# A change to a kernel

A Trainium2 kernel in Tile for eight cores. Each change is traced through the code before it is run; then its result is given, and at the end why.

## The inputs

From the reference program:

~~~python
kernel_name = 'mk_conv_seq_d1_conv_nhwc192_r4_ff4c45'
~~~

The reference program's inputs, by name, type and shape, before any split over the cores:

~~~text
x: bfloat16 [16, 56, 56, 48]
L0_conv_norm1_g: bfloat16 [48]
L0_conv_norm1_b: bfloat16 [48]
L0_conv_qkv_w: bfloat16 [48, 144]
L0_conv_qkv_b: bfloat16 [144]
L0_conv_rpb_table: bfloat16 [169, 6]
L0_conv_proj_w: bfloat16 [48, 48]
L0_conv_proj_b: bfloat16 [48]
L0_conv_norm2_g: bfloat16 [48]
L0_conv_norm2_b: bfloat16 [48]
L0_conv_fc1_w: bfloat16 [48, 192]
L0_conv_fc1_b: bfloat16 [192]
L0_conv_fc2_w: bfloat16 [192, 48]
L0_conv_fc2_b: bfloat16 [48]
~~~

## The kernel

This version passes the check below.

~~~python
from contextlib import ExitStack
import ml_dtypes
import numpy as np
import concourse.bass as bass
import concourse.tile as tile
from concourse import mybir
from concourse.kernels.custom_comms.operand import get_peer_info
from concourse.libnrt import PhysicalAddress, logical_to_physical_core_id
BF = mybir.dt.bfloat16
F32 = mybir.dt.float32
OP = mybir.AluOpType
AF = mybir.ActivationFunctionType
AX = mybir.AxisListType
ET = mybir.EngineType
SCALE = 8 ** -0.5
EPS = 1e-5
NCH = 4
NK = 3
def input_shard_spec():
    return {"x": (("core_a", "core_b", "hbm"), None, None, None)}
def _constants():
    c = {}
    c["ident"] = np.eye(128)
    bm = np.zeros((128, 96))
    bm[0:48, 0:48] = 1
    bm[48:96, 48:96] = 1
    c["bm"] = bm
    id1 = np.zeros((128, 112))
    id1[0:112, 0:112] = np.eye(112)
    id1[112, :] = 1
    c["id1"] = id1
    mk = np.zeros((128, 3, 49))
    for kp in range(49):
        k = 48 - kp
        kj, ki = divmod(k, 7)
        for q in range(49):
            qj, qi = divmod(q, 7)
            r = (ki >= 4) != (qi >= 4)
            cc = (kj >= 4) != (qj >= 4)
            mk[kp, 0, q] = -100.0 if r else 0
            mk[kp, 1, q] = -100.0 if cc else 0
            mk[kp, 2, q] = -100.0 if (r or cc) else 0
    c["mask"] = mk.reshape(128, 147)
    ones = np.zeros((128, 6, 32))
    for h in range(6):
        ones[0:49, h, h] = 1
        ones[64:113, h, 6 + h] = 1
    ones[0:49, 0, 12:] = 1
    c["ones"] = ones.reshape(128, 192)
    rep = np.zeros((128, 128))
    for col in range(96):
        rep[96 + col // 48 * 6 + col % 48 // 8, col] = 1
    c["rep"] = rep
    off, cols, parts = {}, 0, []
    for n, a in c.items():
        off[n] = (cols, a.shape[1])
        cols += a.shape[1]
        parts.append(a)
    k6 = np.zeros((128, 128))
    for k in range(49):
        k6[48 - k, k] = 1
        k6[48 - k, 64 + k] = 1
    bf = ml_dtypes.bfloat16
    return np.concatenate(parts, 1).astype(bf), off, np.tile(k6, (1, 48)).astype(bf)
def _pieces(ch):
    out = []
    for h in range(2):
        c0 = (h * 28 + ch * 7 + 3) % 56
        segs = [(0, c0, 7)] if c0 + 7 <= 56 else [(0, c0, 56 - c0), (56 - c0, 0, 7 - (56 - c0))]
        for t0, cc, n in segs:
            out.append((h * 56, 53, 3, t0, cc, n))
            out.append((h * 56 + 53, 3, 0, t0, cc, n))
    return out
def kernel(tc, ins, outs):
    nc = tc.nc
    out = outs[0]
    x_d = ins["x"]
    g = {k[len("L0_conv_"):]: v for k, v in ins.items() if k != "x"}
    cst_np, off, k6_np = _constants()
    cst_d = nc.inline_tensor(cst_np, name="cst")
    k6_d = nc.inline_tensor(k6_np, name="k6c")
    V, S, P, T = nc.vector, nc.scalar, nc.gpsimd, nc.tensor
    def dap(t, offset, ap):
        full = t[tuple(slice(None) for _ in t.shape)]
        return bass.AP(tensor=full.tensor, offset=offset, ap=ap)
    def after(inst, prev, why):
        tc.add_manual_dep(inst.ins, prev.ins.name, mybir.DependencyInfo(mybir.DependencyClass.NoSync, mybir.DependencyReason.DATA), reason=why)
    with ExitStack() as es:
        cp = es.enter_context(tc.sbuf_pool(name="cp", bufs=1))
        wk = es.enter_context(tc.sbuf_pool(name="wk", bufs=2))
        ps_s = es.enter_context(tc.psum_pool(name="ps_s", bufs=2))
        ps_a = es.enter_context(tc.psum_pool(name="ps_a", bufs=1))
        ps_g = es.enter_context(tc.psum_pool(name="ps_g", bufs=3))
        xall = cp.tile([112, 2, 28, 48], BF, name="xall")
        def load_x(eng, t0, n, h):
            c0 = (h * 28 + t0 + 3) % 56
            for p0, np_, r0 in ((h * 56, 53, 3), (h * 56 + 53, 3, 0)):
                eng.dma_start(
                    out=xall[p0 : p0 + np_, :, t0 : t0 + n, :],
                    in_=x_d[:, r0 : r0 + np_, c0 : c0 + n, :].rearrange("b r t c -> r b t c"),
                )
        S.preload_act_table_set("natural_log_exp_and_others")
        load_x(nc.sync, 0, 7, 0)
        load_x(nc.scalar, 0, 7, 1)
        cst = cp.tile([128, cst_np.shape[1]], BF, name="cst_s")
        nc.scalar.dma_start(out=cst[:], in_=cst_d[:, :])
        C = {n: cst[:, o : o + w] for n, (o, w) in off.items()}
        qkvw = cp.tile([96, 144], BF, name="qkvw")
        nc.sync.dma_start(out=qkvw[:], in_=dap(g["qkv_w"], 0, [[0, 2], [144, 48], [1, 144]]))
        vrow = cp.tile([1, 736], BF, name="vrow")
        vo = {}
        vpos = 0
        def vload(eng, name, n, src):
            nonlocal vpos
            vo[name] = vrow[0:1, vpos : vpos + n]
            eng.dma_start(out=vo[name], in_=src)
            vpos += n
        vload(nc.gpsimd, "n1g", 96, dap(g["norm1_g"], 0, [[0, 2], [1, 48]]))
        vload(nc.gpsimd, "n1b", 96, dap(g["norm1_b"], 0, [[0, 2], [1, 48]]))
        vload(nc.gpsimd, "qb", 48, g["qkv_b"][0:48].unsqueeze(0))
        K6 = [cp.tile([128, 6, 8, 128], BF, name=f"k6_{i}") for i in range(NK)]
        def k6_init(eng, i):
            eng.dma_start(out=K6[i][:].rearrange("p h w c -> p (h w c)"), in_=k6_d[:, :])
        rpb = cp.tile([49, 7, 42], BF, name="rpb")
        for kj in range(7):
            eng = (nc.sync, nc.scalar)[kj % 2]
            eng.dma_start(out=rpb[7 * kj : 7 * kj + 7, :, :], in_=dap(g["rpb_table"], 6 * kj, [[78, 7], [78, 7], [1, 42]]))
        k6_init(nc.sync, 0)
        load_x(nc.scalar, 7, 21, 0)
        load_x(nc.scalar, 7, 18, 1)
        load_x(nc.scalar, 25, 3, 1)
        k6_init(nc.sync, 1)
        projw = cp.tile([96, 48], BF, name="projw")
        fc1w = cp.tile([96, 192], BF, name="fc1w")
        fc2w = cp.tile([128, 2, 48], BF, name="fc2w")
        X1 = [cp.tile([113, 7, 2, 48], BF, name=f"x1_{ch}") for ch in range(NCH)]
        def late_loads():
            k6_init(nc.sync, 2)
            vload(nc.sync, "vb", 48, g["qkv_b"][96:144].unsqueeze(0))
            vload(nc.sync, "pb", 48, g["proj_b"][:].unsqueeze(0))
            vload(nc.sync, "n2g", 96, dap(g["norm2_g"], 0, [[0, 2], [1, 48]]))
            vload(nc.sync, "n2b", 48, g["norm2_b"][:].unsqueeze(0))
            vload(nc.sync, "f1", 128, g["fc1_b"][0:128].unsqueeze(0))
            vload(nc.sync, "f1b", 128, dap(g["fc1_b"], 128, [[0, 2], [1, 64]]))
            nc.sync.dma_start(out=projw[:], in_=dap(g["proj_w"], 0, [[0, 2], [48, 48], [1, 48]]))
            nc.sync.dma_start(out=fc1w[:], in_=dap(g["fc1_w"], 0, [[0, 2], [192, 48], [1, 192]]))
            nc.sync.dma_start(out=fc2w[:, 0, :], in_=g["fc2_w"][0:128, :])
            nc.sync.dma_start(out=fc2w[:, 1, :], in_=dap(g["fc2_w"], 128 * 48, [[0, 2], [48, 64], [1, 48]]))
            for ch in range(NCH):
                nc.sync.dma_start(out=X1[ch][112:113, :, :, :].rearrange("p t b c -> p (t b) c"), in_=dap(g["fc2_b"], 0, [[0, 1], [0, 14], [1, 48]]))
        es.enter_context(tc.manual_schedule(engines={ET.PE, ET.Activation, ET.DVE}))
        one = cp.tile([1, 1], BF, name="one")
        V.memset(one[:], 1.0)
        mhalf = cp.tile([112, 14], F32, name="mhalf")
        V.memset(mhalf[:], -0.5)
        scal = cp.tile([96, 2], F32, name="scal")
        chk = cp.tile([128, 16], F32, name="chk")
        V.memset(chk[:], 0.0)
        U32 = mybir.dt.uint32
        Q6, Q6f, VB, Z2 = [], [], [], []
        for i in range(2):
            Z2.append(cp.tile([96, 8, 2, 64], BF, name=f"z2_{i}"))
        for i in range(3):
            VB.append(cp.tile([128, 8, 6, 128], BF, name=f"vb_{i}"))
        for i in range(3):
            Q6f.append(cp.tile([128, 2352], BF, name=f"q6_{i}"))
            Q6.append(Q6f[i][:].rearrange("p (h w k) -> p h w k", h=6, w=8))
        P.memset(Q6f[0][64:128, :].bitcast(U32), 0)
        P.memset(VB[0][:].bitcast(U32), 0)
        for i in range(2):
            P.memset(Z2[i][:].bitcast(U32), 0)
        RST = []
        for i in range(2):
            rst = cp.tile([128, 392], BF, name=f"rst{i}")
            P.memset(rst[0:96, :].bitcast(U32), 0)
            RST.append(rst)
        P.memset(Q6f[1][64:128, :].bitcast(U32), 0)
        P.memset(VB[1][:].bitcast(U32), 0)
        P.memset(Q6f[2][64:128, :].bitcast(U32), 0)
        P.memset(VB[2][:].bitcast(U32), 0)
        OT = []
        for ch in range(NCH):
            ot = cp.tile([128, 784], BF, name=f"ot_{ch}")
            P.memset(ot[96:128, :], 1.0)
            OT.append(ot)
        bm3 = C["bm"][0:96, :].rearrange("p (a c) -> p a c", a=2)
        def stats(src, shape, sq_eng, act_rstd):
            sh = list(shape)
            n = int(np.prod(sh[1:]))
            names = "abcd"[: len(sh) - 1]
            flat = lambda ap: ap.rearrange(f"p {' '.join(names)} -> p ({' '.join(names)})") if len(sh) > 2 else ap
            r2 = wk.tile(sh + [2], BF, name="r2", tag=f"r2{n}", bufs=3)
            sq = wk.tile(sh + [48], F32, name="sq", tag=f"sq{n}", bufs=1)
            if sq_eng == "act":
                S.activation(out=sq[:], in_=src, func=AF.Square)
            else:
                P.tensor_tensor(out=sq[:], in0=src, in1=src, op=OP.mult)
            s1 = wk.tile(sh, F32, name="s1", tag=f"s1{n}")
            s2 = wk.tile(sh, F32, name="s2", tag=f"s2{n}")
            V.tensor_reduce(out=s1[:], in_=src, axis=AX.X, op=OP.add)
            yield r2
            V.tensor_reduce(out=s2[:], in_=sq[:], axis=AX.X, op=OP.add)
            mm = wk.tile(sh, F32, name="mm", tag=f"mm{n}")
            V.tensor_tensor(out=mm[:], in0=s1[:], in1=s1[:], op=OP.mult)
            V.scalar_tensor_tensor(out=mm[:], in0=s2[:], scalar=48.0, in1=mm[:], op0=OP.mult, op1=OP.subtract)
            V.tensor_scalar(out=mm[:], in0=mm[:], scalar1=0.0, scalar2=EPS * 2304, op0=OP.max, op1=OP.add)
            yield r2
            rs = wk.tile(sh, F32, name="rs", tag=f"rs{n}")
            r2v = r2[:].rearrange(f"p {' '.join(names)} e -> p ({' '.join(names)}) e")
            if act_rstd:
                S.activation(out=flat(rs[:]), in_=flat(mm[:]), func=AF.Ln, scale=1.0 / 2304)
                S.activation(out=r2v, in_=flat(rs[:]).unsqueeze(2).to_broadcast([sh[0], n, 2]), func=AF.Exp, scale=-0.5)
            else:
                P.tensor_tensor(out=flat(rs[:]), in0=flat(mm[:]), in1=mhalf[:, 0:n], op=OP.pow)
                V.tensor_scalar(out=r2v, in0=flat(rs[:]).unsqueeze(2).to_broadcast([sh[0], n, 2]), scalar1=48.0, scalar2=None, op0=OP.mult)
            yield r2
        def xslice(c0, n):
            return xall[:, :, 7 * c0 : 7 * (c0 + n), :]
        r2s = {}
        st0 = stats(xslice(0, 1), [112, 2, 7], "act", True)
        colf = cp.tile([96, 4], F32, name="colf")
        colb = cp.tile([96, 4], BF, name="colb")
        pc = ps_g.tile([128, 512], F32, name="pc", tag="g")
        T.matmul(pc[0:96, 0:1], vo["n1g"], one[:], start=True, stop=True)
        T.matmul(pc[0:96, 1:2], vo["n1b"], one[:], start=True, stop=True)
        V.tensor_copy(out=colf[:, 0:2], in_=pc[0:96, 0:2])
        V.tensor_copy(out=colb[:, 0:2], in_=colf[:, 0:2])
        r2s[0] = (next(st0), 0)
        V.tensor_copy(out=scal[:], in_=C["bm"][0:96, 0:96].rearrange("p (a c) -> p a c", a=2)[:, :, 0])
        wraw = cp.tile([96, 2, 2, 48], BF, name="wraw")
        for a in range(2):
            V.tensor_tensor(
                out=wraw[:, :, a, :].rearrange("p m (d h) -> p m d h", h=6),
                in0=qkvw[:, 0:96].rearrange("p (m h d) -> p m d h", m=2, h=6),
                in1=bm3[:, a, :].rearrange("p (d h) -> p d h", h=6).unsqueeze(1).to_broadcast([96, 2, 8, 6]),
                op=OP.mult,
            )
        wg = cp.tile([96, 240], BF, name="wg")
        V.tensor_scalar(out=wg[:, 0:192], in0=wraw[:].rearrange("p m a c -> p (m a c)"), scalar1=colf[:, 0:1], scalar2=None, op0=OP.mult)
        V.tensor_scalar(out=wg[:, 192:240], in0=qkvw[:, 96:144], scalar1=colf[:, 0:1], scalar2=None, op0=OP.mult)
        next(st0)
        next(st0)
        qbr = cp.tile([1, 2, 8, 6], BF, name="qbr")
        V.tensor_copy(out=qbr[:], in_=vo["qb"].rearrange("p (h d) -> p d h", h=6).unsqueeze(1).to_broadcast([1, 2, 8, 6]))
        pw = ps_g.tile([128, 512], F32, name="pw", tag="g")
        T.matmul(pw[0:96, 0:240], C["bm"][0:96, :], wg[:], start=True, stop=True)
        T.matmul(pw[0:96, 256:257], wraw[:, 0].rearrange("p a c -> p (a c)"), colb[:, 1:2], start=True, stop=False)
        T.matmul(pw[0:96, 256:257], qbr[:].rearrange("p a d h -> p (a d h)"), one[:], start=False, stop=True)
        wc = cp.tile([96, 240], BF, name="wc")
        bqs = cp.tile([96, 1], F32, name="bqs")
        wq, wk_, wv = wc[:, 0:96], wc[:, 96:192], wc[:, 192:240]
        def early2():
            V.scalar_tensor_tensor(out=wc[:], in0=pw[0:96, 0:240], scalar=-1.0 / 48, in1=wg[:], op0=OP.mult, op1=OP.add)
            V.tensor_scalar(out=bqs[:], in0=pw[0:96, 256:257], scalar1=SCALE, scalar2=None, op0=OP.mult)
        bias = cp.tile([49, 4, 6, 49], BF, name="bias")
        def bias_init():
            V.tensor_copy(out=bias[:, 0].rearrange("p h (j i) -> p h j i", j=7), in_=rpb[:].rearrange("p i (j h) -> p h j i", h=6))
            for m in range(3):
                mk = C["mask"][0:49, m * 49 : m * 49 + 49]
                V.tensor_tensor(out=bias[:, m + 1], in0=bias[:, 0], in1=mk.unsqueeze(1).to_broadcast([49, 6, 49]), op=OP.add)
        def q6_init(i, v0, cpy):
            cpy(out=Q6[i][0:49, :, 0:7, :], in_=bias[:, v0].unsqueeze(2).to_broadcast([49, 6, 7, 49]))
            cpy(out=Q6[i][0:49, :, 7, :], in_=bias[:, v0 + 1])
        def vb_init(i):
            V.tensor_copy(out=VB[i][:, :, :, 96:128], in_=C["ones"].rearrange("p (h c) -> p h c", h=6).unsqueeze(1).to_broadcast([128, 8, 6, 32]))
        def setup_late():
            pc = ps_g.tile([128, 512], F32, name="pc2", tag="g")
            T.matmul(pc[0:96, 0:1], vo["n2g"], one[:], start=True, stop=True)
            T.matmul(pc[0:48, 1:2], vo["n2b"], one[:], start=True, stop=True)
            T.matmul(pc[0:48, 2:3], qkvw[0:48, 96:144], colb[0:48, 1:2], start=True, stop=False)
            T.matmul(pc[0:48, 2:3], vo["vb"], one[:], start=False, stop=True)
            V.tensor_copy(out=colf[:, 2:3], in_=pc[0:96, 0:1])
            V.tensor_copy(out=colb[0:48, 2:4], in_=pc[0:48, 1:3])
            wp2 = cp.tile([128, 2, 48], BF, name="wp2")
            V.memset(wp2[:], 0.0)
            V.tensor_tensor(out=wp2[0:96], in0=projw[:].unsqueeze(1).to_broadcast([96, 2, 48]), in1=bm3, op=OP.mult)
            wg1 = cp.tile([96, 192], BF, name="wg1")
            V.tensor_scalar(out=wg1[:], in0=fc1w[:], scalar1=colf[:, 2:3], scalar2=None, op0=OP.mult)
            hi = cp.tile([48, 2, 64], BF, name="hi")
            V.tensor_copy(out=hi[:], in_=fc1w[0:48, 128:192].unsqueeze(1).to_broadcast([48, 2, 64]))
            p2 = ps_g.tile([128, 512], F32, name="p2", tag="g")
            T.matmul(p2[96:97, 0:48], colb[0:48, 3:4], projw[0:48, :], start=True, stop=False)
            T.matmul(p2[96:97, 0:48], one[:], vo["pb"], start=False, stop=True)
            V.tensor_copy(out=wp2[96:97], in_=p2[96:97, 0:48].unsqueeze(1).to_broadcast([1, 2, 48]))
            p3 = ps_g.tile([128, 512], F32, name="p3", tag="g")
            T.matmul(p3[0:96, 0:192], C["bm"][0:96, :], wg1[:], start=True, stop=True)
            T.matmul(p3[:, 200:201], fc1w[0:48, 0:128], colb[0:48, 2:3], start=True, stop=False)
            T.matmul(p3[:, 200:201], vo["f1"], one[:], start=False, stop=True)
            T.matmul(p3[:, 201:202], hi[:].rearrange("p a c -> p (a c)"), colb[0:48, 2:3], start=True, stop=False)
            T.matmul(p3[:, 201:202], vo["f1b"], one[:], start=False, stop=True)
            wc1 = cp.tile([96, 192], BF, name="wc1")
            V.scalar_tensor_tensor(out=wc1[:], in0=p3[0:96, 0:192], scalar=-1.0 / 48, in1=wg1[:], op0=OP.mult, op1=OP.add)
            b1 = cp.tile([128, 2], F32, name="b1")
            V.tensor_copy(out=b1[:], in_=p3[:, 200:202])
            w1 = cp.tile([96, 3, 128], BF, name="w1")
            for a in range(2):
                V.tensor_scalar(out=w1[:, a, :], in0=wc1[:, 0:128], scalar1=scal[:, a : a + 1], scalar2=None, op0=OP.mult)
                V.tensor_scalar(out=w1[:, 2, a * 64 : a * 64 + 64], in0=wc1[:, 128:192], scalar1=scal[:, a : a + 1], scalar2=None, op0=OP.mult)
            w2 = cp.tile([128, 96], BF, name="w2")
            V.memset(w2[:], 0.0)
            V.tensor_copy(out=w2[0:64, 0:48], in_=fc2w[0:64, 1, :])
            V.tensor_copy(out=w2[64:128, 48:96], in_=fc2w[64:128, 1, :])
            return wp2, w1, b1, w2
        zs, zTs = {}, {}
        def prep_z(ch):
            r2, o = r2s[ch]
            z = zs[ch] = wk.tile([112, 7, 2, 48], BF, name="z")
            for b in range(2):
                V.tensor_tensor(
                    out=z[:, :, b, :].rearrange("p t (c d) -> p t c d", d=2),
                    in0=xall[:, b, 7 * ch : 7 * ch + 7, :].rearrange("p t (c d) -> p t c d", d=2),
                    in1=r2[:, b, o : o + 7].unsqueeze(2).to_broadcast([112, 7, 24, 2]),
                    op=OP.mult,
                )
        def transposes(z):
            pt = ps_g.tile([96, 7, 112], BF, name="pt", tag="g")
            for t in range(7):
                T.transpose(pt[:, t, :], z[:, t].rearrange("p b c -> p (b c)"), C["ident"][0:112, 0:112])
            return pt
        def prep_t(ch):
            pt = transposes(zs.pop(ch))
            zT = zTs[ch] = wk.tile([96, 784], BF, name="zT")
            V.tensor_copy(out=zT[:].rearrange("p (w t i) -> p t w i", w=16, t=7), in_=pt[:].rearrange("p t (w i) -> p t w i", w=16))
        def bufs(u):
            return K6[u % NK], Q6[u % 3], VB[u % 3], Z2[u % 2]
        def zt_of(u):
            return zTs[u // 2][:, u % 2 * 392 : u % 2 * 392 + 392]
        def half_k(u):
            k6 = bufs(u)[0]
            pk = ps_g.tile([96, 392], F32, name="pk", tag="g")
            T.matmul(pk[:], wk_, zt_of(u), start=True, stop=True)
            kk = wk.tile([96, 8, 49], BF, name="kk")
            V.tensor_copy(out=kk[:].rearrange("p w k -> p (w k)"), in_=pk[:])
            for a in range(2):
                nc.sync.dma_start(out=k6[49 + 8 * a : 57 + 8 * a, :, :, 64 * a : 64 * a + 49], in_=kk[48 * a : 48 * a + 48, :, :])
        def half_q(u):
            q6 = bufs(u)[1]
            pq = ps_g.tile([96, 392], F32, name="pq", tag="g")
            T.matmul(pq[:], wq, zt_of(u), start=True, stop=True)
            qq = wk.tile([96, 392], BF, name="qq")
            V.tensor_scalar(out=qq[:], in0=pq[:], scalar1=SCALE, scalar2=bqs[:, 0:1], op0=OP.mult, op1=OP.add)
            nc.sync.dma_start(out=q6[49:65, :, :, :], in_=qq[:])
        def half_z(u, dma):
            z2 = bufs(u)[3]
            zt = zt_of(u).rearrange("p (w k) -> p w k", w=8)
            for a in range(2):
                if dma:
                    nc.sync.dma_start(out=z2[48 * a : 48 * a + 48, :, a, 0:49], in_=zt[48 * a : 48 * a + 48])
                else:
                    V.tensor_scalar(out=z2[:, :, a, 0:49], in0=zt, scalar1=scal[:, a : a + 1], scalar2=None, op0=OP.mult)
        def half_v(u):
            vb, z2 = bufs(u)[2:]
            pv = ps_g.tile([128, 8, 48], F32, name="pv", tag="g")
            for w in range(8):
                T.matmul(pv[:, w, :], z2[:, w].rearrange("p a k -> p (a k)"), wv, start=True, stop=True)
            vc = wk.tile([128, 8, 6, 8], BF, name="vc")
            S.copy(out=vc[:].rearrange("p w h d -> p (w h d)"), in_=pv[:].rearrange("p w c -> p (w c)"))
            for a in range(2):
                lo = a * 64
                o = vb[lo : lo + 49].rearrange("p w h c -> p w (h c)")[:, :, a * 48 : a * 48 + 1]
                dst = bass.AP(tensor=o.tensor, offset=o.offset, ap=[list(o.ap[0]), [768, 8], [136, 6], [1, 8]])
                P.tensor_copy(out=dst, in_=vc[lo : lo + 49])
        ps, avs, osbs = {}, {}, {}
        def scores(G):
            u, gp = divmod(G, 4)
            k6, q6 = bufs(u)[:2]
            s = ps_s.tile([128, 2, 512], F32, name="s")
            for j in range(2):
                w = gp * 2 + j
                for h in range(6):
                    T.matmul(s[:, j, h * 49 : h * 49 + 49], k6[:, h, w, :], q6[:, h, w, :], start=True, stop=True)
            p = ps[G] = wk.tile([128, 2, 294], BF, name="p", tag="big", bufs=7)
            S.activation(out=p[:], in_=s[:, :, 0:294], func=AF.Exp)
        def weigh(G):
            if G < 0:
                return
            u, gp = divmod(G, 4)
            vb = bufs(u)[2]
            if gp == 0:
                avs[u] = ps_a.tile([128, 392], F32, name="av")
            p = ps.pop(G)
            for j in range(2):
                w = gp * 2 + j
                for h in range(6):
                    T.matmul(avs[u][:, w * 49 : w * 49 + 49], vb[:, w, h, :], p[:, j, h * 49 : h * 49 + 49], start=(h == 0), stop=(h == 5))
        def post1(u):
            if u < 0:
                return
            av = avs.pop(u)
            osb = osbs[u] = wk.tile([128, 392], BF, name="osb")
            rst = RST[u % 2]
            ln = wk.tile([128, 392], F32, name="ln", bufs=1)
            S.activation(out=ln[96:128, :], in_=av[96:128, :], func=AF.Ln)
            S.activation(out=rst[96:128, :], in_=ln[96:128, :], func=AF.Exp, scale=-1.0, accum_out=chk[96:128, 8 + u : 9 + u])
            S.activation(out=osb[:], in_=av[:], func=AF.Copy, accum_out=chk[:, u : u + 1])
        def post2(u):
            if u < 0:
                return
            ch, n = divmod(u, 2)
            pr = ps_g.tile([128, 392], F32, name="pr", tag="g")
            T.matmul(pr[:], C["rep"], RST[u % 2][:], start=True, stop=True)
            sh = "p (w t i) -> p w t i"
            V.tensor_tensor(
                out=OT[ch][0:96].rearrange("p (t w i) -> p w t i", t=7, w=16)[:, n * 8 : n * 8 + 8],
                in0=osbs.pop(u)[0:96].rearrange(sh, w=8, t=7),
                in1=pr[0:96].rearrange(sh, w=8, t=7),
                op=OP.mult,
            )
        hTs = {}
        def mlp_a(ch, act_rstd=True):
            wp2 = W[0]
            x1, ot = X1[ch], OT[ch]
            for t0, nt in ((0, 4), (4, 3)):
                p = ps_g.tile([112, nt, 96], F32, name="pp", tag="g")
                for t in range(nt):
                    T.matmul(p[:, t, :], ot[:, (t0 + t) * 112 : (t0 + t) * 112 + 112], wp2[:].rearrange("p a c -> p (a c)"), start=True, stop=False)
                    T.matmul(p[:, t, :], C["ident"][0:112, 0:112], xall[:, :, 7 * ch + t0 + t, :], start=False, stop=True)
                S.copy(out=x1[0:112, t0 : t0 + nt].rearrange("p t b c -> p (t b c)"), in_=p[:].rearrange("p t c -> p (t c)"))
            yield
            src = x1[0:112].rearrange("p t b c -> p (t b) c")
            st = stats(src, [112, 14], "pool", act_rstd)
            r2 = next(st)
            yield
            next(st)
            next(st)
            yield
            z = wk.tile([112, 7, 2, 48], BF, name="z")
            V.tensor_tensor(
                out=z[:].rearrange("p t b (c d) -> p (t b) c d", d=2),
                in0=src.rearrange("p g (c d) -> p g c d", d=2),
                in1=r2[:].unsqueeze(2).to_broadcast([112, 14, 24, 2]),
                op=OP.mult,
            )
            yield
            pt = transposes(z)
            hT = hTs[ch] = cp.tile([96, 784], BF, name=f"hT{ch}")
            V.tensor_copy(out=hT[:], in_=pt[:].rearrange("p t c -> p (t c)"))
            yield
        gls = {}
        def mlp_b1(ch):
            _, w1, b1, w2 = W
            for a in range(3):
                gl = gls[ch, a] = wk.tile([128, 784], BF, name="gl", tag="big", bufs=7)
                pf = ps_s.tile([128, 2, 512], F32, name="s")
                for n in range(2):
                    T.matmul(pf[:, n, 0:392], w1[:, a, :], hTs[ch][:, n * 392 : n * 392 + 392], start=True, stop=True)
                S.activation(out=gl[:].rearrange("p (n c) -> p n c", n=2), in_=pf[:, :, 0:392], func=AF.Gelu, bias=b1[:, a // 2 : a // 2 + 1])
        def mlp_b2(ch, y):
            _, w1, b1, w2 = W
            x1 = X1[ch]
            gl = [gls.pop((ch, a)) for a in range(3)]
            for t0, nt in ((0, 4), (4, 3)):
                p = ps_g.tile([112, nt, 2, 48], F32, name="py", tag="g")
                for t in range(nt):
                    c = (t0 + t) * 112
                    pf = p[:, t].rearrange("p b c -> p (b c)")
                    T.matmul(pf, C["id1"][0:113, :], x1[:, t0 + t].rearrange("p b c -> p (b c)"), start=True, stop=False)
                    T.matmul(pf, gl[2][:, c : c + 112], w2[:], start=False, stop=False)
                    T.matmul(p[:, t, 0], gl[0][:, c : c + 112], fc2w[:, 0, :], start=False, stop=False)
                    T.matmul(p[:, t, 1], gl[1][:, c : c + 112], fc2w[:, 0, :], start=False, stop=True)
                V.tensor_copy(out=y[:, :, t0 : t0 + nt, :].rearrange("p b t c -> p t b c"), in_=p[:])
        ybuf = cp.tile([112, NCH, 8, 672], BF, name="ybuf")
        cc = es.enter_context(tc.collective(replica_groups=[list(range(8))], shared_outs=[ybuf[:, :, :, :]], sems=NCH))
        def send(ch, y):
            recv = cc.sems[ch]
            for arm in tc.SwitchCoreId([ET.Pool, ET.SP], n=256):
                rank = arm.logical % 8
                base = arm.logical - rank
                dst = PhysicalAddress.from_phys(logical_to_physical_core_id(base, arm.node_id_4), node_id=arm.node_id_4)
                peer = get_peer_info(arm.pa, dst)
                cc.remote_dma(ybuf[:, ch, rank, :], y[:].rearrange("p b t c -> p (b t c)"), remote_sem=recv, pid=dst.pnc, routing_id=dst.rid, dma_engine_mask=peer.peer_dma_mask)
                if rank == 0:
                    tot = 0
                    for r in range(8):
                        pa = PhysicalAddress.from_phys(logical_to_physical_core_id(base + r, arm.node_id_4), node_id=arm.node_id_4)
                        tot += bin(get_peer_info(pa, dst).peer_dma_mask).count("1")
                    cc.wait_inc(recv, tot, acquire=[ybuf[:, ch, :, :]])
                    yv = ybuf[:, ch, :, :].rearrange("p r (b t c) -> p (r b) t c", b=2, t=7)
                    for p0, np_, r0, t0, c0, n in _pieces(ch):
                        nc.sync.dma_start(
                            out=out[:, r0 : r0 + np_, c0 : c0 + n, :].rearrange("b r t c -> r b t c"),
                            in_=yv[p0 : p0 + np_, :, t0 : t0 + n, :],
                        )
        Y = [cp.tile([112, 2, 7, 48], BF, name=f"y{ch}") for ch in range(NCH)]
        W = []
        prep_z(0)
        early2()
        bias_init()
        prep_t(0)
        q6_init(0, 0, V.tensor_copy)
        half_k(0)
        half_q(0)
        half_z(0, False)
        half_v(0)
        q6_init(1, 0, S.copy)
        vb_init(0)
        half_k(1)
        half_q(1)
        half_z(1, False)
        late_loads()
        st1 = stats(xslice(1, 1), [112, 2, 7], "act", True)
        r2s[1] = (next(st1), 0)
        half_v(1)
        next(st1)
        next(st1)
        prep_z(1)
        vb_init(1)
        q6_init(2, 0, S.copy)
        prep_t(1)
        vb_init(2)
        ma = None
        for u in range(8):
            G = 4 * u
            nxt = u + 2 < 8
            scores(G)
            weigh(G - 2)
            if nxt:
                half_k(u + 2)
                half_z(u + 2, True)
            if u % 2 == 1 and u >= 3:
                ma = mlp_a((u - 3) // 2)
                next(ma)
            elif ma:
                next(ma)
                ma = None
            scores(G + 1)
            weigh(G - 1)
            post1(u - 1)
            if u == 5:
                q6_init(1, 2, V.tensor_copy)
            if nxt:
                half_q(u + 2)
            if u in (0, 2):
                stx = stats(xslice(u // 2 + 2, 1), [112, 2, 7], "pool", True)
                r2s[u // 2 + 2] = (next(stx), 0)
            if ma:
                next(ma)
            if u in (1, 3):
                prep_z((u + 3) // 2)
            scores(G + 2)
            weigh(G)
            if u == 1:
                W.extend(setup_late())
            if u in (0, 2):
                next(stx)
                next(stx)
            if ma:
                next(ma)
            if u in (1, 3):
                prep_t((u + 3) // 2)
            scores(G + 3)
            weigh(G + 1)
            post2(u - 1)
            if nxt:
                half_v(u + 2)
            if ma:
                next(ma)
        weigh(30)
        weigh(31)
        next(ma)
        post1(7)
        post2(7)
        ma = mlp_a(3, False)
        next(ma)
        next(ma)
        mlp_b1(0)
        next(ma)
        mlp_b1(1)
        mlp_b2(0, Y[0])
        send(0, Y[0])
        next(ma)
        next(ma)
        mlp_b1(2)
        mlp_b2(1, Y[1])
        send(1, Y[1])
        mlp_b1(3)
        mlp_b2(2, Y[2])
        send(2, Y[2])
        mlp_b2(3, Y[3])
        send(3, Y[3])
~~~

## The check

Each version is built for the chip and then run in the instruction-level simulator with its race detector on. The run must end, and the outputs must be finite and agree with the reference within bounds. A version can fail by a data race, a semaphore race, a deadlock, NaN or inf, wrong values, a read of memory that it has not written, or a refusal by the build. The simulator fills memory that was never written with NaN and refuses most reads of bytes that still belong to an earlier tile. Tile gives a tile its slot at its first write; tiles of one tag take their slots in the order in which the code first writes them, while other ready work may be reordered; a deadlock over slots is found when the kernel is built.

## Change 1, to the kernel above

~~~diff
--- before.py
+++ after.py
@@ -56,7 +56,7 @@
         off[n] = (cols, a.shape[1])
         cols += a.shape[1]
         parts.append(a)
-    k6 = np.zeros((128, 128))
+    k6 = np.zeros((64, 128))
     for k in range(49):
         k6[48 - k, k] = 1
         k6[48 - k, 64 + k] = 1
@@ -103,8 +103,6 @@
         load_x(nc.sync, 0, 7, 0)
         load_x(nc.scalar, 0, 7, 1)
         cst = cp.tile([128, cst_np.shape[1]], BF, name="cst_s")
-        nc.scalar.dma_start(out=cst[:], in_=cst_d[:, :])
-        C = {n: cst[:, o : o + w] for n, (o, w) in off.items()}
         qkvw = cp.tile([96, 144], BF, name="qkvw")
         nc.sync.dma_start(out=qkvw[:], in_=dap(g["qkv_w"], 0, [[0, 2], [144, 48], [1, 144]]))
         vrow = cp.tile([1, 736], BF, name="vrow")
@@ -115,27 +113,29 @@
             vo[name] = vrow[0:1, vpos : vpos + n]
             eng.dma_start(out=vo[name], in_=src)
             vpos += n
-        vload(nc.gpsimd, "n1g", 96, dap(g["norm1_g"], 0, [[0, 2], [1, 48]]))
-        vload(nc.gpsimd, "n1b", 96, dap(g["norm1_b"], 0, [[0, 2], [1, 48]]))
-        vload(nc.gpsimd, "qb", 48, g["qkv_b"][0:48].unsqueeze(0))
-        K6 = [cp.tile([128, 6, 8, 128], BF, name=f"k6_{i}") for i in range(NK)]
+        vload(nc.scalar, "n1g", 96, dap(g["norm1_g"], 0, [[0, 2], [1, 48]]))
+        nc.scalar.dma_start(out=cst[:], in_=cst_d[:, :])
+        C = {n: cst[:, o : o + w] for n, (o, w) in off.items()}
+        vload(nc.scalar, "n1b", 96, dap(g["norm1_b"], 0, [[0, 2], [1, 48]]))
+        K6 = [cp.tile([128, 6144], BF, name=f"k6_{i}") for i in range(NK)]
         def k6_init(eng, i):
-            eng.dma_start(out=K6[i][:].rearrange("p h w c -> p (h w c)"), in_=k6_d[:, :])
+            eng.dma_start(out=K6[i][0:64, :], in_=k6_d[:, :])
         rpb = cp.tile([49, 7, 42], BF, name="rpb")
         for kj in range(7):
-            eng = (nc.sync, nc.scalar)[kj % 2]
-            eng.dma_start(out=rpb[7 * kj : 7 * kj + 7, :, :], in_=dap(g["rpb_table"], 6 * kj, [[78, 7], [78, 7], [1, 42]]))
+            nc.sync.dma_start(out=rpb[7 * kj : 7 * kj + 7, :, :], in_=dap(g["rpb_table"], 6 * kj, [[78, 7], [78, 7], [1, 42]]))
+        vload(nc.sync, "qb", 48, g["qkv_b"][0:48].unsqueeze(0))
         k6_init(nc.sync, 0)
-        load_x(nc.scalar, 7, 21, 0)
-        load_x(nc.scalar, 7, 18, 1)
-        load_x(nc.scalar, 25, 3, 1)
-        k6_init(nc.sync, 1)
+        load_x(nc.sync, 7, 7, 0)
+        load_x(nc.sync, 7, 7, 1)
         projw = cp.tile([96, 48], BF, name="projw")
         fc1w = cp.tile([96, 192], BF, name="fc1w")
         fc2w = cp.tile([128, 2, 48], BF, name="fc2w")
         X1 = [cp.tile([113, 7, 2, 48], BF, name=f"x1_{ch}") for ch in range(NCH)]
         def late_loads():
             k6_init(nc.sync, 2)
+            load_x(nc.sync, 14, 14, 0)
+            load_x(nc.sync, 14, 11, 1)
+            load_x(nc.sync, 25, 3, 1)
             vload(nc.sync, "vb", 48, g["qkv_b"][96:144].unsqueeze(0))
             vload(nc.sync, "pb", 48, g["proj_b"][:].unsqueeze(0))
             vload(nc.sync, "n2g", 96, dap(g["norm2_g"], 0, [[0, 2], [1, 48]]))
@@ -154,8 +154,11 @@
         mhalf = cp.tile([112, 14], F32, name="mhalf")
         V.memset(mhalf[:], -0.5)
         scal = cp.tile([96, 2], F32, name="scal")
-        chk = cp.tile([128, 16], F32, name="chk")
+        chk = cp.tile([128, 8], F32, name="chk")
         V.memset(chk[:], 0.0)
+        smax = cp.tile([128, 392], F32, name="smax")
+        zero = cp.tile([128, 1], F32, name="zero")
+        V.memset(zero[:], 0.0)
         U32 = mybir.dt.uint32
         Q6, Q6f, VB, Z2 = [], [], [], []
         for i in range(2):
@@ -165,26 +168,30 @@
         for i in range(3):
             Q6f.append(cp.tile([128, 2352], BF, name=f"q6_{i}"))
             Q6.append(Q6f[i][:].rearrange("p (h w k) -> p h w k", h=6, w=8))
+        S.activation(out=K6[0][64:128, :].bitcast(F32), in_=zero[64:128, :].to_broadcast([64, 3072]), func=AF.Copy)
         P.memset(Q6f[0][64:128, :].bitcast(U32), 0)
         P.memset(VB[0][:].bitcast(U32), 0)
         for i in range(2):
             P.memset(Z2[i][:].bitcast(U32), 0)
+        P.memset(K6[1][64:128, :].bitcast(U32), 0)
+        P.memset(Q6f[1][64:128, :].bitcast(U32), 0)
         RST = []
         for i in range(2):
             rst = cp.tile([128, 392], BF, name=f"rst{i}")
             P.memset(rst[0:96, :].bitcast(U32), 0)
             RST.append(rst)
-        P.memset(Q6f[1][64:128, :].bitcast(U32), 0)
         P.memset(VB[1][:].bitcast(U32), 0)
+        P.memset(K6[2][64:128, :].bitcast(U32), 0)
         P.memset(Q6f[2][64:128, :].bitcast(U32), 0)
         P.memset(VB[2][:].bitcast(U32), 0)
+        P.memset(smax[:], 0.0)
         OT = []
         for ch in range(NCH):
             ot = cp.tile([128, 784], BF, name=f"ot_{ch}")
             P.memset(ot[96:128, :], 1.0)
             OT.append(ot)
         bm3 = C["bm"][0:96, :].rearrange("p (a c) -> p a c", a=2)
-        def stats(src, shape, sq_eng, act_rstd):
+        def stats(src, shape, sq_eng, act_rstd, s1=None, s1_out=None):
             sh = list(shape)
             n = int(np.prod(sh[1:]))
             names = "abcd"[: len(sh) - 1]
@@ -195,16 +202,16 @@
                 S.activation(out=sq[:], in_=src, func=AF.Square)
             else:
                 P.tensor_tensor(out=sq[:], in0=src, in1=src, op=OP.mult)
-            s1 = wk.tile(sh, F32, name="s1", tag=f"s1{n}")
+            if s1 is None:
+                s1 = s1_out
+                V.tensor_reduce(out=s1, in_=src, axis=AX.X, op=OP.add)
+            yield r2
             s2 = wk.tile(sh, F32, name="s2", tag=f"s2{n}")
-            V.tensor_reduce(out=s1[:], in_=src, axis=AX.X, op=OP.add)
-            yield r2
             V.tensor_reduce(out=s2[:], in_=sq[:], axis=AX.X, op=OP.add)
             mm = wk.tile(sh, F32, name="mm", tag=f"mm{n}")
-            V.tensor_tensor(out=mm[:], in0=s1[:], in1=s1[:], op=OP.mult)
+            V.tensor_tensor(out=mm[:], in0=s1, in1=s1, op=OP.mult)
             V.scalar_tensor_tensor(out=mm[:], in0=s2[:], scalar=48.0, in1=mm[:], op0=OP.mult, op1=OP.subtract)
             V.tensor_scalar(out=mm[:], in0=mm[:], scalar1=0.0, scalar2=EPS * 2304, op0=OP.max, op1=OP.add)
-            yield r2
             rs = wk.tile(sh, F32, name="rs", tag=f"rs{n}")
             r2v = r2[:].rearrange(f"p {' '.join(names)} e -> p ({' '.join(names)}) e")
             if act_rstd:
@@ -214,10 +221,13 @@
                 P.tensor_tensor(out=flat(rs[:]), in0=flat(mm[:]), in1=mhalf[:, 0:n], op=OP.pow)
                 V.tensor_scalar(out=r2v, in0=flat(rs[:]).unsqueeze(2).to_broadcast([sh[0], n, 2]), scalar1=48.0, scalar2=None, op0=OP.mult)
             yield r2
+        S1X = [cp.tile([112, 2, 7], F32, name=f"s1x{ch}") for ch in range(NCH)]
+        def stats1(ch, eng):
+            return stats(xall[:, :, 7 * ch : 7 * ch + 7, :], [112, 2, 7], eng, True, s1_out=S1X[ch][:])
         def xslice(c0, n):
             return xall[:, :, 7 * c0 : 7 * (c0 + n), :]
         r2s = {}
-        st0 = stats(xslice(0, 1), [112, 2, 7], "act", True)
+        st0 = stats1(0, "act")
         colf = cp.tile([96, 4], F32, name="colf")
         colb = cp.tile([96, 4], BF, name="colb")
         pc = ps_g.tile([128, 512], F32, name="pc", tag="g")
@@ -239,7 +249,6 @@
         V.tensor_scalar(out=wg[:, 0:192], in0=wraw[:].rearrange("p m a c -> p (m a c)"), scalar1=colf[:, 0:1], scalar2=None, op0=OP.mult)
         V.tensor_scalar(out=wg[:, 192:240], in0=qkvw[:, 96:144], scalar1=colf[:, 0:1], scalar2=None, op0=OP.mult)
         next(st0)
-        next(st0)
         qbr = cp.tile([1, 2, 8, 6], BF, name="qbr")
         V.tensor_copy(out=qbr[:], in_=vo["qb"].rearrange("p (h d) -> p d h", h=6).unsqueeze(1).to_broadcast([1, 2, 8, 6]))
         pw = ps_g.tile([128, 512], F32, name="pw", tag="g")
@@ -253,16 +262,18 @@
             V.scalar_tensor_tensor(out=wc[:], in0=pw[0:96, 0:240], scalar=-1.0 / 48, in1=wg[:], op0=OP.mult, op1=OP.add)
             V.tensor_scalar(out=bqs[:], in0=pw[0:96, 256:257], scalar1=SCALE, scalar2=None, op0=OP.mult)
         bias = cp.tile([49, 4, 6, 49], BF, name="bias")
-        def bias_init():
-            V.tensor_copy(out=bias[:, 0].rearrange("p h (j i) -> p h j i", j=7), in_=rpb[:].rearrange("p i (j h) -> p h j i", h=6))
-            for m in range(3):
-                mk = C["mask"][0:49, m * 49 : m * 49 + 49]
-                V.tensor_tensor(out=bias[:, m + 1], in0=bias[:, 0], in1=mk.unsqueeze(1).to_broadcast([49, 6, 49]), op=OP.add)
+        def bias_init(v):
+            if v == 0:
+                V.tensor_copy(out=bias[:, 0].rearrange("p h (j i) -> p h j i", j=7), in_=rpb[:].rearrange("p i (j h) -> p h j i", h=6))
+            else:
+                mk = C["mask"][0:49, (v - 1) * 49 : v * 49]
+                V.tensor_tensor(out=bias[:, v], in0=bias[:, 0], in1=mk.unsqueeze(1).to_broadcast([49, 6, 49]), op=OP.add)
         def q6_init(i, v0, cpy):
             cpy(out=Q6[i][0:49, :, 0:7, :], in_=bias[:, v0].unsqueeze(2).to_broadcast([49, 6, 7, 49]))
             cpy(out=Q6[i][0:49, :, 7, :], in_=bias[:, v0 + 1])
         def vb_init(i):
             V.tensor_copy(out=VB[i][:, :, :, 96:128], in_=C["ones"].rearrange("p (h c) -> p h c", h=6).unsqueeze(1).to_broadcast([128, 8, 6, 32]))
+        W = {}
         def setup_late():
             pc = ps_g.tile([128, 512], F32, name="pc2", tag="g")
             T.matmul(pc[0:96, 0:1], vo["n2g"], one[:], start=True, stop=True)
@@ -271,36 +282,41 @@
             T.matmul(pc[0:48, 2:3], vo["vb"], one[:], start=False, stop=True)
             V.tensor_copy(out=colf[:, 2:3], in_=pc[0:96, 0:1])
             V.tensor_copy(out=colb[0:48, 2:4], in_=pc[0:48, 1:3])
-            wp2 = cp.tile([128, 2, 48], BF, name="wp2")
+            yield
+            wp2 = W["p"] = cp.tile([128, 98], BF, name="wp2")
             V.memset(wp2[:], 0.0)
-            V.tensor_tensor(out=wp2[0:96], in0=projw[:].unsqueeze(1).to_broadcast([96, 2, 48]), in1=bm3, op=OP.mult)
+            V.tensor_tensor(out=wp2[0:96, 0:96].rearrange("p (a c) -> p a c", a=2), in0=projw[:].unsqueeze(1).to_broadcast([96, 2, 48]), in1=bm3, op=OP.mult)
             wg1 = cp.tile([96, 192], BF, name="wg1")
             V.tensor_scalar(out=wg1[:], in0=fc1w[:], scalar1=colf[:, 2:3], scalar2=None, op0=OP.mult)
             hi = cp.tile([48, 2, 64], BF, name="hi")
             V.tensor_copy(out=hi[:], in_=fc1w[0:48, 128:192].unsqueeze(1).to_broadcast([48, 2, 64]))
-            p2 = ps_g.tile([128, 512], F32, name="p2", tag="g")
-            T.matmul(p2[96:97, 0:48], colb[0:48, 3:4], projw[0:48, :], start=True, stop=False)
-            T.matmul(p2[96:97, 0:48], one[:], vo["pb"], start=False, stop=True)
-            V.tensor_copy(out=wp2[96:97], in_=p2[96:97, 0:48].unsqueeze(1).to_broadcast([1, 2, 48]))
+            yield
             p3 = ps_g.tile([128, 512], F32, name="p3", tag="g")
+            T.matmul(p3[96:97, 256:304], colb[0:48, 3:4], projw[0:48, :], start=True, stop=False)
+            T.matmul(p3[96:97, 256:304], one[:], vo["pb"], start=False, stop=True)
             T.matmul(p3[0:96, 0:192], C["bm"][0:96, :], wg1[:], start=True, stop=True)
             T.matmul(p3[:, 200:201], fc1w[0:48, 0:128], colb[0:48, 2:3], start=True, stop=False)
             T.matmul(p3[:, 200:201], vo["f1"], one[:], start=False, stop=True)
             T.matmul(p3[:, 201:202], hi[:].rearrange("p a c -> p (a c)"), colb[0:48, 2:3], start=True, stop=False)
             T.matmul(p3[:, 201:202], vo["f1b"], one[:], start=False, stop=True)
+            V.tensor_copy(out=wp2[96:97, 0:96].rearrange("p (a c) -> p a c", a=2), in_=p3[96:97, 256:304].unsqueeze(1).to_broadcast([1, 2, 48]))
             wc1 = cp.tile([96, 192], BF, name="wc1")
             V.scalar_tensor_tensor(out=wc1[:], in0=p3[0:96, 0:192], scalar=-1.0 / 48, in1=wg1[:], op0=OP.mult, op1=OP.add)
-            b1 = cp.tile([128, 2], F32, name="b1")
+            b1 = W["b1"] = cp.tile([128, 2], F32, name="b1")
             V.tensor_copy(out=b1[:], in_=p3[:, 200:202])
-            w1 = cp.tile([96, 3, 128], BF, name="w1")
+            yield
+            wps = cp.tile([128, 2], F32, name="wps")
+            V.tensor_reduce(out=wps[:], in_=wp2[:, 0:96].rearrange("p (a c) -> p a c", a=2), axis=AX.X, op=OP.add)
+            V.tensor_copy(out=wp2[:, 96:98], in_=wps[:])
+            w1 = W["1"] = cp.tile([96, 3, 128], BF, name="w1")
             for a in range(2):
                 V.tensor_scalar(out=w1[:, a, :], in0=wc1[:, 0:128], scalar1=scal[:, a : a + 1], scalar2=None, op0=OP.mult)
                 V.tensor_scalar(out=w1[:, 2, a * 64 : a * 64 + 64], in0=wc1[:, 128:192], scalar1=scal[:, a : a + 1], scalar2=None, op0=OP.mult)
-            w2 = cp.tile([128, 96], BF, name="w2")
+            w2 = W["2"] = cp.tile([128, 96], BF, name="w2")
             V.memset(w2[:], 0.0)
             V.tensor_copy(out=w2[0:64, 0:48], in_=fc2w[0:64, 1, :])
             V.tensor_copy(out=w2[64:128, 48:96], in_=fc2w[64:128, 1, :])
-            return wp2, w1, b1, w2
+            yield
         zs, zTs = {}, {}
         def prep_z(ch):
             r2, o = r2s[ch]
@@ -322,7 +338,7 @@
             zT = zTs[ch] = wk.tile([96, 784], BF, name="zT")
             V.tensor_copy(out=zT[:].rearrange("p (w t i) -> p t w i", w=16, t=7), in_=pt[:].rearrange("p t (w i) -> p t w i", w=16))
         def bufs(u):
-            return K6[u % NK], Q6[u % 3], VB[u % 3], Z2[u % 2]
+            return K6[u % NK][:].rearrange("p (h w c) -> p h w c", h=6, w=8), Q6[u % 3], VB[u % 3], Z2[u % 2]
         def zt_of(u):
             return zTs[u // 2][:, u % 2 * 392 : u % 2 * 392 + 392]
         def half_k(u):
@@ -338,7 +354,7 @@
             pq = ps_g.tile([96, 392], F32, name="pq", tag="g")
             T.matmul(pq[:], wq, zt_of(u), start=True, stop=True)
             qq = wk.tile([96, 392], BF, name="qq")
-            V.tensor_scalar(out=qq[:], in0=pq[:], scalar1=SCALE, scalar2=bqs[:, 0:1], op0=OP.mult, op1=OP.add)
+            S.activation(out=qq[:], in_=pq[:], func=AF.Identity, bias=bqs[:, 0:1], scale=SCALE)
             nc.sync.dma_start(out=q6[49:65, :, :, :], in_=qq[:])
         def half_z(u, dma):
             z2 = bufs(u)[3]
@@ -391,8 +407,9 @@
             rst = RST[u % 2]
             ln = wk.tile([128, 392], F32, name="ln", bufs=1)
             S.activation(out=ln[96:128, :], in_=av[96:128, :], func=AF.Ln)
-            S.activation(out=rst[96:128, :], in_=ln[96:128, :], func=AF.Exp, scale=-1.0, accum_out=chk[96:128, 8 + u : 9 + u])
-            S.activation(out=osb[:], in_=av[:], func=AF.Copy, accum_out=chk[:, u : u + 1])
+            V.tensor_copy(out=osb[:], in_=av[:])
+            S.activation(out=rst[96:128, :], in_=ln[96:128, :], func=AF.Exp, scale=-1.0, accum_out=chk[96:128, u : u + 1])
+            P.tensor_tensor(out=smax[96:128, :], in0=smax[96:128, :], in1=osb[96:128, :], op=OP.add)
         def post2(u):
             if u < 0:
                 return
@@ -408,20 +425,25 @@
             )
         hTs = {}
         def mlp_a(ch, act_rstd=True):
-            wp2 = W[0]
+            wp2 = W["p"]
             x1, ot = X1[ch], OT[ch]
+            s1 = wk.tile([112, 14], F32, name="s1", tag="s1p")
             for t0, nt in ((0, 4), (4, 3)):
-                p = ps_g.tile([112, nt, 96], F32, name="pp", tag="g")
+                p = ps_g.tile([112, nt, 98], F32, name="pp", tag="g")
                 for t in range(nt):
-                    T.matmul(p[:, t, :], ot[:, (t0 + t) * 112 : (t0 + t) * 112 + 112], wp2[:].rearrange("p a c -> p (a c)"), start=True, stop=False)
-                    T.matmul(p[:, t, :], C["ident"][0:112, 0:112], xall[:, :, 7 * ch + t0 + t, :], start=False, stop=True)
-                S.copy(out=x1[0:112, t0 : t0 + nt].rearrange("p t b c -> p (t b c)"), in_=p[:].rearrange("p t c -> p (t c)"))
-            yield
+                    T.matmul(p[:, t, :], ot[:, (t0 + t) * 112 : (t0 + t) * 112 + 112], wp2[:], start=True, stop=False)
+                    T.matmul(p[:, t, 0:96], C["ident"][0:112, 0:112], xall[:, :, 7 * ch + t0 + t, :], start=False, stop=True)
+                S.copy(out=x1[0:112, t0 : t0 + nt].rearrange("p t b c -> p t (b c)"), in_=p[:, :, 0:96])
+                V.tensor_tensor(
+                    out=s1[:, 2 * t0 : 2 * (t0 + nt)].rearrange("p (t b) -> p t b", b=2),
+                    in0=p[:, :, 96:98],
+                    in1=S1X[ch][:, :, t0 : t0 + nt].rearrange("p b t -> p t b"),
+                    op=OP.add,
+                )
             src = x1[0:112].rearrange("p t b c -> p (t b) c")
-            st = stats(src, [112, 14], "pool", act_rstd)
+            st = stats(src, [112, 14], "pool", act_rstd, s1=s1[:])
             r2 = next(st)
             yield
-            next(st)
             next(st)
             yield
             z = wk.tile([112, 7, 2, 48], BF, name="z")
@@ -438,7 +460,7 @@
             yield
         gls = {}
         def mlp_b1(ch):
-            _, w1, b1, w2 = W
+            w1, b1, w2 = W["1"], W["b1"], W["2"]
             for a in range(3):
                 gl = gls[ch, a] = wk.tile([128, 784], BF, name="gl", tag="big", bufs=7)
                 pf = ps_s.tile([128, 2, 512], F32, name="s")
@@ -446,7 +468,7 @@
                     T.matmul(pf[:, n, 0:392], w1[:, a, :], hTs[ch][:, n * 392 : n * 392 + 392], start=True, stop=True)
                 S.activation(out=gl[:].rearrange("p (n c) -> p n c", n=2), in_=pf[:, :, 0:392], func=AF.Gelu, bias=b1[:, a // 2 : a // 2 + 1])
         def mlp_b2(ch, y):
-            _, w1, b1, w2 = W
+            w1, b1, w2 = W["1"], W["b1"], W["2"]
             x1 = X1[ch]
             gl = [gls.pop((ch, a)) for a in range(3)]
             for t0, nt in ((0, 4), (4, 3)):
@@ -482,70 +504,74 @@
                             in_=yv[p0 : p0 + np_, :, t0 : t0 + n, :],
                         )
         Y = [cp.tile([112, 2, 7, 48], BF, name=f"y{ch}") for ch in range(NCH)]
-        W = []
+        bias_init(0)
+        bias_init(1)
         prep_z(0)
         early2()
-        bias_init()
         prep_t(0)
         q6_init(0, 0, V.tensor_copy)
         half_k(0)
         half_q(0)
         half_z(0, False)
         half_v(0)
-        q6_init(1, 0, S.copy)
+        k6_init(nc.sync, 1)
         vb_init(0)
+        st1 = stats1(1, "act")
+        r2s[1] = (next(st1), 0)
+        q6_init(1, 0, V.tensor_copy)
         half_k(1)
         half_q(1)
         half_z(1, False)
+        next(st1)
+        half_v(1)
         late_loads()
-        st1 = stats(xslice(1, 1), [112, 2, 7], "act", True)
-        r2s[1] = (next(st1), 0)
-        half_v(1)
-        next(st1)
-        next(st1)
         prep_z(1)
         vb_init(1)
-        q6_init(2, 0, S.copy)
-        prep_t(1)
-        vb_init(2)
+        late = None
         ma = None
+        stx = None
         for u in range(8):
             G = 4 * u
             nxt = u + 2 < 8
             scores(G)
             weigh(G - 2)
+            if u == 0:
+                prep_t(1)
+                q6_init(2, 0, V.tensor_copy)
             if nxt:
                 half_k(u + 2)
                 half_z(u + 2, True)
+            if u in (0, 2):
+                stx = stats1(u // 2 + 2, "pool")
+                r2s[u // 2 + 2] = (next(stx), 0)
+            if u == 1:
+                next(late)
+            if ma:
+                next(ma)
+            scores(G + 1)
+            weigh(G - 1)
+            post1(u - 1)
+            if nxt:
+                half_q(u + 2)
+            if u == 0:
+                vb_init(2)
+                late = setup_late()
+                next(late)
+            if u in (1, 3):
+                prep_z((u + 3) // 2)
+            if ma:
+                next(ma)
+                ma = None
             if u % 2 == 1 and u >= 3:
                 ma = mlp_a((u - 3) // 2)
                 next(ma)
-            elif ma:
-                next(ma)
-                ma = None
-            scores(G + 1)
-            weigh(G - 1)
-            post1(u - 1)
-            if u == 5:
-                q6_init(1, 2, V.tensor_copy)
-            if nxt:
-                half_q(u + 2)
-            if u in (0, 2):
-                stx = stats(xslice(u // 2 + 2, 1), [112, 2, 7], "pool", True)
-                r2s[u // 2 + 2] = (next(stx), 0)
-            if ma:
-                next(ma)
-            if u in (1, 3):
-                prep_z((u + 3) // 2)
             scores(G + 2)
             weigh(G)
-            if u == 1:
-                W.extend(setup_late())
-            if u in (0, 2):
-                next(stx)
-                next(stx)
-            if ma:
-                next(ma)
+            if u == 0:
+                next(late)
+            if u == 4:
+                bias_init(2)
+                bias_init(3)
             if u in (1, 3):
                 prep_t((u + 3) // 2)
             scores(G + 3)
@@ -553,24 +579,30 @@
             post2(u - 1)
             if nxt:
                 half_v(u + 2)
+            if u == 0:
+                next(late)
+            if u in (0, 2):
+                next(stx)
+            if u == 4:
+                q6_init(1, 2, V.tensor_copy)
             if ma:
                 next(ma)
         weigh(30)
+        next(ma)
         weigh(31)
+        post1(7)
         next(ma)
-        post1(7)
         post2(7)
+        mlp_b1(0)
         ma = mlp_a(3, False)
         next(ma)
+        mlp_b1(1)
         next(ma)
-        mlp_b1(0)
-        next(ma)
-        mlp_b1(1)
         mlp_b2(0, Y[0])
         send(0, Y[0])
         next(ma)
+        mlp_b1(2)
         next(ma)
-        mlp_b1(2)
         mlp_b2(1, Y[1])
         send(1, Y[1])
         mlp_b1(3)
~~~

### Trace

1. Hunks in order.
 - `k6` has 64 rows. The `cst` load moves after `n1g`, `K6` becomes flat `[128, 6144]`, and `k6_init` fills rows 0:64 only.
 - `rpb`, `qb` and the `xall` loads of columns 7..27 move to sync. `xall` columns 14..27 move into `late_loads`.
 - `chk` shrinks to 8 columns. `smax` and `zero` are new. Rows 64:128 of each K6 get zero writers.
 - `stats` takes `s1`/`s1_out` and loses a yield. `S1X` tiles are new.
 - `bias_init(v)` works per variant. `setup_late` becomes a generator filling dict `W`. `wp2` gets 98 columns and p2 moves into p3.
 - `half_q` evacuates on ScalarE. `post1` copies `av` on VectorE and adds into `smax`.
 - `mlp_a` uses 98-column PSUM tiles and the `s1p` tag. The call order of the main loop changes.

2. Is every K6 byte written before the matmuls contract over 128 rows? `np.tile(k6, (1, 48))` is 64 x 6144, matching `K6[i][0:64, :]`. Rows 64:128 come from `S.activation(out=K6[0][64:128, :].bitcast(F32)...` and two Pool memsets; 6144 bf16 are 3072 fp32. `half_k` a=1 writes rows 57..64, so row 64 is zeroed earlier in code, then partly overwritten. `k6_init(nc.sync, 1)` precedes `half_k(1)`, and `late_loads` initialises K6[2] before `half_k(2)` at u=0. `zero` is memset before the ACT read. All rows are covered.

3. `xall`: does moving the loads lose a column? Columns 0:7 come at the start, then `7,7` for both halves. Late come `14,14,0`, `14,11,1` and `25,3,1`. For h=1, t0=14 gives c0=45 and 45+11=56; t0=25 gives c0=0. For h=0, c0=17 runs to 31. `stats1(1, ...)` reads 7..13 before `late_loads`, and those are loaded. `stats1(2, "pool")` runs at u=0, after it.

4. vrow offsets total 96+96+48+48+48+96+48+128+128 = 736, the tile's width. `vo["qb"]` is filled before `qbr`.

5. Generator counts. `stats` now yields twice: st0, st1 and stx each get two `next` calls, the second finishing `r2` before `prep_z`. `setup_late` yields four times: three `next(late)` at u=0 and one at u=1, while `mlp_a` first reads `W["p"]` at u=3. `mlp_a` yields four times. For ch 0 the calls are two at u=3 and two at u=4, then `ma = None`. ch 1 takes u=5 and u=6. ch 2 takes two at u=7 and two after `weigh(30)`/`weigh(31)`. `mlp_a(3)` gets four after `mlp_b1(0)`. `hTs[0]`, `hTs[1]`, `hTs[2]`, `hTs[3]` all exist before their `mlp_b1`. No StopIteration and no missing chunk.

6. Bias variants. `q6_init(0..2, 0)` reads `bias[:, 0]` and `bias[:, 1]`, both made at the start. `bias_init(2)` and `(3)` run at u=4, before `q6_init(1, 2, ...)` at its end. Q6[1] serves units 1, 4 and 7. Is unit 4 still reading? `scores(19)` precedes the rewrite in code and the tile dependency holds the write behind it. `half_q(7)`, at u=5, writes rows 49:65 afterwards, while the rewrite touches 0:49. The mask slice `(v - 1) * 49` matches the old m.

7. p3 bank. The group at `p3[96:97, 256:304]` starts and finishes before the next start. Later starts clear the written bits of its quadrant but not the data, as the Trainium skill's PSUM page says. Nothing accumulates into 256:304 afterwards, so the copy into `wp2[96:97, 0:96]` reads right values.

8. `pp` tile: `[112, 4, 98]` fp32 is 1568 bytes, one bank. Per t, the first matmul writes 98 columns with start, and the second adds to 0:96 with bits set. Columns 96:98 never see stop=True. Is that a fault? On the PSUM page last_mm acts as 0x0, so on the chip the data stands. The next t's start clears bits of already finished columns only.

9. Is the new `s1` right? `wps` sums each 48-column half of `wp2` after the bias row 96 was placed; rows 97..127 are zero. Columns 96:98 thus give the projection's sum per b. `S1X` supplies the sum of x, rearranged `p b t -> p t b`, to match s1's (t b) order. S1X[0..3] are written before loop, before loop, at u=0 and at u=2. Rounding `wps` to bf16 disturbs only s1 squared inside the variance, because mean removal lives in `wc1`. That perturbation is small.

10. Two engines now read one bank: in `post1` ACT reads `av[96:128]` and DVE copies `av[:]`; in `mlp_a` `S.copy` and `V.tensor_tensor` read `p`. The PSUM page counts read against read as a collision. Does anything order them? The accesses are to one tile, and Tile's bank tracker serialises any same-bank pair of two engines within a tensor. That orders both pairs.

11. Operands. `AF.Identity` with pointer bias and immediate scale yields SCALE*x+bqs, the old formula; identity sits in every table set on the ScalarE page. Pool's `smax` add reads SBUF only; `smax` is memset and rows 96:128 of `osb` are written by the copy. `chk` column u is at most 7. The `V.tensor_tensor` has one PSUM input.

12. Slots. In "g" (3 slots), every tile is evacuated right after its matmuls; `pw` waits through `bias_init` and `prep_z(0)`, which take none. `av` (1 slot): `post1(u-1)` precedes `weigh(G)` with gp=0. `sq14` (1 slot): stx finishes at the end of u=2, before `mlp_a` at u=3; st1 comes after st0's reduction. `zT` (2): `prep_t(2)` at u=1 follows `half_z(3)` and `half_q(3)`, and reuses chunk 0's slot, whose last reads precede the loop. `z` (2): prep and transpose pairs do not exceed two. "big" (7): all `p` are consumed by `weigh(31)`; gl takes 6, and `mlp_b2(0)` frees 3 before `mlp_b1(2)`. `osb` (2): the Pool read of unit u needs its own copy and the earlier writes of `smax`, so its release does not depend on a later unit.

13. VB and Q6. `vb_init(2)` at u=0 precedes `half_v(2)`; `q6_init(2)` precedes `half_q(2)`; `prep_t(1)` precedes `half_k(2)`. Pool memsets of Q6f[1], Q6f[2], VB[1] and VB[2] remain ahead in code. SBUF grows by about 2 KiB, chiefly `smax` (1568 bytes). The exchange and its semaphores are untouched.

14. Weighing: no step leaves a fault open. The riskiest new access is the ACT and DVE reading of `av` and `pp` in one bank, closed by the same-tile ordering across engines. Next is the bf16 row-sum feeding the variance, which should stay far inside bounds. The forecast is a pass.

Verdict before the run: it passes the check (chance of passing: 83 in 100).

### Result

The version passed the check.

## Why change 1 passed

A near version was refused by the build:

~~~text
AssertionError: tensor_tensor on nc.gpsimd: max with in0 dt.bfloat16, in1 dt.bfloat16 and out dt.bfloat16 has no Pool-engine datapath: with a floating-point out the Pool engine runs only pow, or add, subtract and mult on floating-point inputs (neuron-cc: NCC_IBIR766 "the Pool engine only supports pow/add/subtract/mult for float TensorTensor", or NCC_IXCG966 / NCC_IXCG083 when in0 is a 32- or 64-bit integer); use nc.vector.tensor_tensor
~~~

From that version to this one:

~~~diff
--- before.py
+++ after.py
@@ -157,5 +157,5 @@
         chk = cp.tile([128, 8], F32, name="chk")
         V.memset(chk[:], 0.0)
-        smax = cp.tile([128, 392], BF, name="smax")
+        smax = cp.tile([128, 392], F32, name="smax")
         zero = cp.tile([128, 1], F32, name="zero")
         V.memset(zero[:], 0.0)
@@ -410,5 +410,5 @@
             V.tensor_copy(out=osb[:], in_=av[:])
             S.activation(out=rst[96:128, :], in_=ln[96:128, :], func=AF.Exp, scale=-1.0, accum_out=chk[96:128, u : u + 1])
-            P.tensor_tensor(out=smax[96:128, :], in0=smax[96:128, :], in1=osb[96:128, :], op=OP.max)
+            P.tensor_tensor(out=smax[96:128, :], in0=smax[96:128, :], in1=osb[96:128, :], op=OP.add)
         def post2(u):
             if u < 0:
~~~

The narrowest place is the new Pool instruction in `post1`: `P.tensor_tensor(out=smax[96:128, :], in0=smax[96:128, :], in1=osb[96:128, :], op=OP.add)`. The near version had `op=OP.max` there with a bf16 `smax`, and the build refused it. Its message gives the rule for `tensor_tensor`: with a floating-point output the Pool engine runs only pow, or add, subtract and mult on floating-point inputs. `OP.add` with `smax` in F32 and `osb` in BF is inside that list; the message objects to the operator, and whether the dtype change was needed as well was not run. The operands are SBUF only, since `V.tensor_copy(out=osb[:], in_=av[:])` has already moved the PSUM data, and `P.memset(smax[:], 0.0)` writes the accumulator first.

The other exposed places also hold. In `post1` and `mlp_a` ScalarE and VectorE read one PSUM bank, which the PSUM page of the Trainium skill counts as a collision even for two reads; each pair reads one tile, and Tile orders a same-bank pair of engines within a tensor. Rows 64:128 of every `K6` are zeroed by the ACT copy or a Pool memset before the matmuls. The row sums in columns 96:98 of `pp` are kept, because the second matmul adds only to `0:96`.

On a chip. No chip run of this version is shown, and a pass in the simulator leaves that open.

The trace in hindsight. The forecast was right. Steps 2, 5, 8 and 10 carry it: K6 coverage, generator counts, the 98-column groups and the shared banks. Step 11 took up the Pool add but checked only memory and initialisation ("Pool's `smax` add reads SBUF only"), never the operator against what Pool can run, which is where the near version was refused.

Step 4's sum 96+96+48+48+48+96+48+128+128 does total 736, so that count stands. Step 6's "`scores(19)`" is the last read of unit 4 and precedes the rewrite; it stands. The pass settles the doubts over the bf16 row sum in step 9 and the slots in step 12, for the build and the simulator only.

To carry over. When a change adds an elementwise instruction on GpSimd, check its operator and dtypes against what that engine can run for that instruction (here, for `tensor_tensor`, pow, add, subtract and mult for a floating-point output), besides checking that no operand is in PSUM.
